# A change to a kernel

A Trainium2 kernel in raw Bass. Each change is traced through the code before it is run; then its result is given, and at the end why.

## The inputs

From the reference program:

~~~python
kernel_name = 'mk_vit_tower_postln_d2_tok_img768_r4_195dc9'
~~~

The reference program's inputs, by name, type and shape:

~~~text
x: float32 [8, 3, 128, 128]
L0_tok_w_patch: float32 [768, 192]
L0_tok_b_patch: float32 [192]
L0_tok_g1: float32 [192]
L0_tok_beta1: float32 [192]
L0_tok_w_qkv: float32 [192, 2304]
L0_tok_w_out: float32 [768, 192]
L0_tok_b_out: float32 [192]
L0_tok_g2: float32 [192]
L0_tok_beta2: float32 [192]
L0_tok_w_ff1: float32 [192, 768]
L0_tok_b_ff1: float32 [768]
L0_tok_w_ff2: float32 [768, 192]
L0_tok_b_ff2: float32 [192]
L0_attn_wq: float32 [4, 192, 192]
L0_attn_wk: float32 [4, 192, 192]
L0_attn_wv: float32 [4, 192, 192]
L0_attn_wo: float32 [4, 192, 192]
L0_attn_w_gate: float32 [192, 768]
L0_attn_w_up: float32 [192, 768]
L0_ffn_v_w: float32 [192]
L0_ffn_v_b: float32 []
L0_ffn_gate_w: float32 [192, 8]
L0_ffn_gate_b: float32 [8]
L0_ffn_w1: float32 [8, 192, 768]
L0_ffn_b1: float32 [8, 768]
L0_ffn_w2: float32 [8, 768, 192]
L0_ffn_b2: float32 [8, 192]
L0_ffn_out_w: float32 [2, 192]
L0_ffn_out_b: float32 [192]
L0_ffn_bk_scale: float32 [192]
L1_attn_log_slope: float32 [12]
L1_attn_Wq: float32 [192, 192]
L1_attn_Wk: float32 [192, 192]
L1_attn_Wv: float32 [192, 192]
L1_attn_Wo: float32 [192, 192]
L1_attn_Wg1: float32 [192, 16]
L1_attn_Wg2: float32 [16, 192]
L1_attn_ln_w: float32 [192]
L1_attn_ln_b: float32 [192]
L1_ffn_moe0_W1: float32 [192, 768]
L1_ffn_moe0_b1: float32 [768]
L1_ffn_moe0_W2: float32 [768, 192]
L1_ffn_moe0_b2: float32 [192]
L1_ffn_A1_W: float32 [5, 192, 768]
L1_ffn_A1_b: float32 [5, 768]
L1_ffn_A2_W: float32 [5, 768, 192]
L1_ffn_A2_b: float32 [5, 192]
L1_ffn_G_W: float32 [6, 192, 2]
L1_ffn_mids: int32 [64]
~~~

## The kernel

This version passes the check below. Parts that the changes do not touch are left out, as marked.

~~~python
from contextlib import ExitStack
import numpy as np
import concourse.bass as bass
from concourse import mybir
F32 = mybir.dt.float32
I32 = mybir.dt.int32
F32R = mybir.dt.float32r
ALU = mybir.AluOpType
ACT = mybir.ActivationFunctionType
AX = mybir.AxisListType
P = 128
B, C, IMG, PATCH = 8, 3, 128, 16
GRID = IMG // PATCH
S = GRID * GRID
T = B * S
NT = T // P
D = 192
DB = D - P
CH = ((0, P), (P, DB))
H = 12
PAIRS = H // 2
DH0 = 64
DH = D // H
MLP = 768
NF = MLP // P
EA = 4
EM = 8
NCLS = 6
NC = NCLS * B
EPS = 1e-5
NEG = -1e30
QK = ((0, 0, P, 0), (1, 0, P, P), (0, P, DB, 2 * P), (1, P, DB, 2 * P + DB))
R_FF1, R_MOE, R_M0, R_A1, R_LNA, R_LNB = 0, NF, NF * 9, NF * 10, NF * 15, NF * 15 + 4
NROWS = R_LNB + 4
WT_BANK = (2, 2, 0, 0)
HT = T // 2
TURNS = ((1, 0), (1, 1), (2, None), (3, None), (4, 0), (4, 1), (5, 0), (5, 1), (6, 0), (6, 1))
def nth(n, g=None):
# ... lines 39 to 44 stand in the diff
def v_bank(e, j):
    return lane(e) if j else 5
TOP_OF = (1, 2, 4, 5)
TURN_OF = {1: 1, 2: 2, 3: 4, 4: 5, 5: 6}
def vit_tower(nc, a, out):
    ctx = ExitStack()
    with ctx:
        def sb(name, shape, dt=F32):
            return ctx.enter_context(nc.sbuf_tensor(name, shape, dt))
        def sem(name):
            return ctx.enter_context(nc.semaphore(name))
        def carve(region):
            at = [0]
            def take(*dims, rows=P):
                n = int(np.prod(dims))
                v = region[0:rows, at[0]:at[0] + n]
                at[0] += n
                assert at[0] <= region.shape[1], at[0]
                names = ["a", "b", "c", "d", "e"][:len(dims)]
                if len(dims) > 1:
                    v = v.rearrange(f"p ({' '.join(names)}) -> p {' '.join(names)}", **dict(zip(names, dims)))
                return v
            return take
        ps = ctx.enter_context(nc.psum_tensor("ps", [P, 8, 512], F32))
        ident = sb("ident", [P, P])
        tok = sb("tok", [P, NT, D])
        xn = sb("xn", [P, NT, D])
        xT = sb("xT", [P, 2, T])
        rowc = sb("rowc", [P, P])
        colc = sb("colc", [P, P])
        bn = sb("bn", [P, NT, 6])
        mv = sb("mv", [P, NT, 2])
        rstd = sb("rstd", [P, NT])
        neghalf = sb("neghalf", [P, NT])
        spare = sb("spare", [P, 2])
        causal = sb("causal", [P, S])
        par_i = sb("par_i", [P, 1], I32)
        parity = sb("parity", [P, 2])
        pair_i = sb("pair_i", [P, 1], I32)
        pair = sb("pair", [P, 2])
        bc = {n: sb("bc_" + n, [P, D]) for n in
              ("b_patch", "b_out", "b_ff2", "ln_w", "ln_b", "m0_b2")}
        gateb = sb("gateb", [P, EM])
        slopes = sb("slopes", [P, H])
        slope = sb("slope", [P, PAIRS])
        dist = sb("dist", [P, S])
        decay = sb("decay", [P, 8, S])
        front = sb("front", [P, 22960])
        wide_at = nc.sbuf_base
        wide = sb("wide", [P, 9216])
        turned_at = nc.sbuf_base
        turned = sb("turned", [P, 9216])
        take = carve(front)
        wqkv = take(2, 3 * H * DH0)
        wout = take(PAIRS, D)
        wpatch = take(2, C, D)
        wff1 = take(2, MLP)
        wff2 = take(NF, D)
        oT0 = take(PAIRS, T)
        qT0 = take(2, T)
        kT0 = take(2, T)
        v0 = take(2, NT, P)
        p0 = take(2, B, S)
        pT0 = take(2, NT, P)
        mx0 = take(2, B)
        v0w = take(NT, 3 * P)
        take = carve(front[:, 9600:])
        xr = take(C, 1024)
        xpT = take(2 * C, T)
        xq = take(C, GRID, P)
        ffh = carve(front[:, 9600 + PAIRS * T:])(NF, T)
        del take
        take = carve(front)
        kb = take(2, B, 2, S), take(2, B // 2, 2, S)
        vz = take(2, NT, PAIRS, 2, 2 * DH)
        qm = take(2, B, 2, S), take(2, B // 2, 2, S)
        gsb = carve(front[:, 2 * 3 * B // 2 * 2 * S * 2 + 2 * NT * PAIRS * 4 * DH:])(NT, D)
        p1 = take(3, PAIRS, 2, S)
        pT1 = take(2, PAIRS, P)
        mx1 = take(2, 2 * PAIRS)
# ... lines 125 to 137 left out
        HALF = 2 * 12 * D
# ... lines 139 to 153 left out
        xs0 = Split(halves[:, HALF:HALF + 4 * T], T, True)
        wqkx = Split(halves[:, 0:HALF], 2 * H * DH0)
# ... lines 156 to 225 left out
        names = """wpatch_in rows_in bcast_in wout_in ff_in raw_in rawg_in small_in
# ... lines 227 to 232 left out
            q0_mm k0_mm v0_mm q0_done k0_done v0_done s0_mm sub0 exp0 p0_done t0_mm pT0_done
# ... lines 234 to 260 left out
        def patch_in(c, half):
            return ps[:, 2 * (c % 2) + half, :].rearrange("p (w hp ph b) -> p ph b hp w", w=4, ph=2, b=B)
        def patch_out(c, half):
            v = xpT[:, 2 * c:2 * c + 2, :].rearrange("p ph (b hp w) -> p ph b hp w", b=B, w=GRID)
            return v[:, :, :, :, 4 * half:4 * half + 4]
        def half(g):
            return slice(0, T) if g is None else slice(HT * g, HT * (g + 1))
# ... lines 268 to 275 left out
        def _(sp):
# ... lines 277 to 293 left out
            for g in range(2):
                w = heads_of(a["w_qkv"], 3, g)
                for dst, rows, m in ((wqkv[:, 0], slice(0, P), 3), (wqkv[0:DB, 1], slice(P, D), 3),
                                     (wqkv[DB:P, 1, 0:(2 + g) * H * DH0], slice(P, D), 2 + g)):
# ... lines 298 to 341 left out
            for e in range(EM):
# ... lines 343 to 345 left out
                for r0, n, at in ((0, P, slice(0, P)), (P, DB, slice(0, DB)), (P, DB, slice(DB, P))):
# ... lines 347 to 354 left out
                    for x in range(5):
                        for c, (r0, n) in enumerate(CH):
                            load(a1w[0:n, x, c], a["a1w"][x, r0:r0 + n], "a_in")
                        load(a2w[:, x], a["a2w"][x].rearrange("(f p) n -> p f n", p=P), "a_in")
                    sp.wait_ge(s["pad_made"], 4)
                    load(a1w[DB:DB + 1, :, 1, :], a["a1b"].rearrange("(o e) f -> o e f", o=1), "a_in")
            for b in range(B):
                if b % 4 < 2:
                    sp.wait_ge(s["fin_ready"], b // 2 + 1 + (b >= B // 2))
                    send(sp, b)
            sp.wait_ge(s["fin_ready"], 5)
            send(sp, B - 1)
            sp.wait_ge(s["out_done"], 16 * (2 * B + 3))
        @block.gpsimd
        def _(pool):
            steps = [0]
            def link(ins):
                steps[0] += 1
                ins.then_inc(s["pool_step"], 1)
                pool.wait_ge(s["pool_step"], steps[0])
            told = {}
            def tell(ins, name):
                told[name] = told.get(name, 0) + 1
                ins.then_inc(s[name], 1)
                pool.wait_ge(s[name], told[name])
            link(pool.memset(ident[:, :], 0.0))
            tell(pool.affine_select(out=ident[:, :], in_=ident[:, :], compare_op=ALU.not_equal, fill=1.0, base=0,
                                    pattern=[[-1, P]], channel_multiplier=1), "ident_made")
            tell(pool.memset(rowc[:, :], 0.0), "rows_zero")
            link(pool.memset(neghalf[:, :], -0.5))
            link(pool.iota(par_i[:, :], pattern=[[0, 1]], base=0, channel_multiplier=1))
            link(pool.iota(pair_i[:, :], pattern=[[0, 1]], base=0, channel_multiplier=1))
            link(pool.memset(causal[:, :], 0.0))
            for h in range(2):
                r = slice(64 * h, 64 * h + 64)
                link(pool.affine_select(out=causal[r], in_=causal[r], compare_op=ALU.is_ge, fill=NEG, base=0,
                                        pattern=[[-1, S]], channel_multiplier=1))
                link(pool.iota(dist[r, :], pattern=[[1, S]], base=0, channel_multiplier=-1,
                               allow_small_or_imprecise_dtypes=True))
            link(pool.memset(lower, 1.0))
            link(pool.affine_select(out=lower, in_=lower, compare_op=ALU.is_gt, fill=0.0, base=0,
                                    pattern=[[1, EM], [-1, EM]], channel_multiplier=0))
            link(pool.memset(alt, -1.0))
            link(pool.memset(alt.rearrange("p (n c) -> p n c", c=2)[:, :, 0], 1.0))
            link(pool.memset(frow, 1.0))
            link(pool.memset(xc, 0.0))
            link(pool.memset(xc[DB:P, 1], 1.0))
            tell(pool.memset(a2bc, 0.0), "consts_made")
            for v in (wqkv[DB:P, 1, 2 * H * DH0:2 * H * DH0 + 3 * P], gw[DB:P, 1, :], vw[DB:P, 1, :], gwc[DB:P, 1, :, :],
                      wvo3[DB:P, 0, 1, :]):
                link(pool.memset(v, 0.0))
            tell(pool.memset(wvo3[DB:P, 1, 1, :], 0.0), "pad_made")
            link(pool.memset(sel, 0.0))
            link(pool.memset(selm, 0.0))
            link(pool.tensor_copy(sel[0:96, 0], ident[0:96, 0:96].rearrange("p (k n) -> p k n", k=3)))
            link(pool.tensor_copy(sel[96:P, 0, :, 0:B], ident[96:P, 96:96 + 3 * B].rearrange("p (k b) -> p k b", k=3)))
            for g in range(3):
                r = slice(32 * g, 32 * g + 32)
                ins = pool.tensor_copy(sel[r, 1, :, B:2 * B],
                                       ident[r, 32 * g:32 * g + 3 * B].rearrange("p (k b) -> p k b", k=3))
                if g < 2:
                    link(ins)
            tell(ins, "sel_made")
            lns = [0]
            def rsqrt(g, rows=P, n=2, first=None):
                lns[0] += 1
                first = 2 * g if first is None else first
                i = slice(first, first + n)
                pool.wait_ge(s["var_ready"], lns[0])
                link(pool.tensor_scalar(rstd[0:rows, i], mv[0:rows, i, 1], EPS, None, ALU.add))
                tell(pool.tensor_tensor(rstd[0:rows, i], rstd[0:rows, i], neghalf[0:rows, i], ALU.pow), "rstd_ready")
            def norm():
                rsqrt(0)
                rsqrt(1)
            def add_bias(name, n):
                pool.wait_ge(s["ln_done"], NT * n)
                if n == 1:
                    pool.wait_ge(s["bcast_in"], 6 * 16)
                for i in range(NT):
                    ins = pool.tensor_tensor(tok[:, i, :], tok[:, i, :], bc[name][:, :], ALU.add)
                tell(ins, "bias_added")
            norm()
            add_bias("b_out", 1)
            pool.wait_ge(s["k0_mm"], PAIRS)
            link(pool.memset(wT[0][DB:P, 1, :], 0.0))
            tell(pool.memset(wT[1][DB:P, 1, :], 0.0), "pad_made")
            norm()
            add_bias("b_ff2", 2)
            pool.wait_ge(s["h_mm"], NF)
            link(pool.memset(wT[2][DB:P, 1, :], 0.0))
            tell(pool.memset(wT[3][DB:P, 1, :], 0.0), "pad_made")
            tell(pool.memset(vz, 0.0), "zeros_made")
            def decay_cut():
                pool.wait_ge(s["decay_exp"], 1)
                for h in range(2):
                    r = slice(64 * h, 64 * h + 64)
                    ins = pool.affine_select(out=decay[r, 0:PAIRS], in_=decay[r, 0:PAIRS], compare_op=ALU.is_ge, fill=0.0, base=0,
                                             pattern=[[0, PAIRS], [1, S]], channel_multiplier=-1)
                    if h == 0:
                        link(ins)
                tell(ins, "decay_done")
            for n in range(EA * NT):
                if n == 11:
                    decay_cut()
                pk = p1[:, n % 3].rearrange("p a m j -> p (a m) j")
                pool.wait_ge(s["sum1_done"], n + 1)
                pool.tensor_tensor(pk, pk, sum1[:, n % 2, :].unsqueeze(2).to_broadcast([P, 2 * PAIRS, S]),
                                   ALU.mult).then_inc(s["p1_done"], 1)
            norm()
            pool.wait_ge(s["chain_in"], 1)
            pool.dma_start(chA[0:8], vrow.rearrange("o (b n) -> o b n", n=S)).then_inc(s["rowmv_in"], 16)
            pool.dma_start(chA[8:16], vrev.rearrange("o (b n) -> o b n", n=S)).then_inc(s["rowmv_in"], 16)
            pool.wait_ge(s["gu_mm"], NT)
            pool.wait_ge(s["silu_done"], NT)
            pool.wait_ge(s["ln_done"], 3 * NT)
            link(pool.memset(wg2[0:DB], 0.0))
            tell(pool.memset(a1w[DB:P, :, 1, :], 0.0), "pad_made")
            pool.wait_ge(s["chain_in"], 2)
            pool.dma_start(chE, chS[8:16]).then_inc(s["chE_in"], 16)
            pool.wait_ge(s["feat_out"], 1)
            for k in range(2):
                pool.dma_start(frow[k:k + 1].rearrange("o (b n) -> o b n", n=S), chF[:, k, :]).then_inc(s["chF_in"], 16)
            pool.wait_ge(s["h_mm"], NF * EM)
            tell(pool.memset(vbd3, 0.0), "zeros_made")
            pool.wait_ge(s["h_mm"], NF * (EM + 1))
            tell(pool.memset(g1T[0:DB], 0.0), "pad_made")
            norm()
            pool.wait_ge(s["xB_mm"], nth(5, 1))
            for i in range(NT):
                ins = pool.tensor_tensor(xn[:, i, :], xn[:, i, :], bc["ln_b"][:, :], ALU.add)
            tell(ins, "bias_added")
            norm()
            pool.wait_ge(s["y_half"], 2)
            tell(pool.memset(hcT, 0.0), "zeros_made")
            norm()
            rsqrt(0)
            rsqrt(0, 96, 1)
            rsqrt(1, n=1)
            rsqrt(1, n=1, first=3)
        @block.scalar
        def _(act):
            for c in range(C):
                act.wait_ge(s["xr_T"], 2 * c + 2)
                act.activation(patch_out(c, 1), patch_in(c, 1), ACT.Copy).then_inc(s["xpT_act"], 1)
            def weights_high(w, raw_w):
                act.activation(w.high, raw_w[:, 0, 0:w.high.shape[1]], ACT.Copy).then_inc(s["wx_hiA"], 1)
                act.activation(w.both, raw_w[:, 1, 0:w.high.shape[1]], ACT.Copy).then_inc(s["wx_hi"], 1)
            def heads_high(g):
                act.wait_ge(wqkv_in[g], 48)
                act.activation(heads_of(wqkx.high, 2, g), heads_of(wqkv[:, 0], 3, g)[:, 0:2],
                               ACT.Copy).then_inc(s["wx_hiA"], 1)
                act.activation(heads_of(wqkx.both, 2, g), heads_of(wqkv[:, 1], 3, g)[:, 0:2],
                               ACT.Copy).then_inc(s["wx_hi"], 1)
                if g == 1:
                    act.activation(wvx.high, heads_of(wqkv[:, 0], 3, g)[:, 2], ACT.Copy)
                    act.activation(wvx.both, heads_of(wqkv[:, 1], 3, g)[:, 2], ACT.Copy).then_inc(s["wv_hi"], 1)
            def tokens_out(n, x, bank, norm=None):
                def out_of(dst, src, c):
                    if norm is None:
                        return act.activation(dst, src, ACT.Copy)
                    r = (R_LNA, R_LNB)[c] + norm
                    return act.activation(dst, src, ACT.Identity, bias=col(r + 1), scale=col(r))
                act.wait_ge(s["xT_mm"], n)
                out_of(xT[:, 0, :], ps[:, bank, :], 0).then_inc(s["xT_act"], 1)
                out_of(x.high, ps[:, bank, :], 0).then_inc(s["xs_hiA"], 1)
                act.wait_ge(s["xT_dve"], n)
                out_of(x.both, ps[:, bank + 1, :], 1).then_inc(s["xs_hi"], 1)
            def part_out(k, g, x, banks, norm=None, both_here=False):
                def out_of(dst, c):
                    src = ps[:, banks[c], 0:dst.shape[1]]
                    if norm is None:
                        return act.activation(dst, src, ACT.Copy)
                    r = (R_LNA, R_LNB)[c] + norm
                    return act.activation(dst, src, ACT.Identity, bias=col(r + 1), scale=col(r))
                act.wait_ge(s["xA_mm"], k)
                out_of(x.high[:, half(g)], 0).then_inc(s["part_hiA"], 1)
                out_of(xT[:, 0, half(g)], 0).then_inc(s["xA_out"], 1)
                if both_here:
                    act.wait_ge(s["xB_mm"], k)
                    out_of(xT[:, 1, half(g)], 1).then_inc(s["xB_out"], 1)
                else:
                    act.wait_ge(s["xB_out"], k)
                out_of(x.both[:, half(g)], 1).then_inc(s["part_hi"], 1)
            heads_high(0)
            def turned_weights(e):
                act.wait_ge(s["wt_mm"], e + 1)
                at0 = WT_BANK[e]
                act.activation(wT[e][:, 0, 0:2 * D], ps[:, at0, 0:2 * D], ACT.Copy)
                act.activation(wT[e][:, 0, 2 * D:3 * D], ps[:, at0 + 1, 0:D], ACT.Copy)
                act.activation(wT[e][0:DB, 1, 2 * D:3 * D], ps[0:DB, at0 + 1, D:2 * D], ACT.Copy)
                if e == 0:
                    act.activation(woT[e][0:96, :, :], ps[0:96, at0 + 3, 0:2 * D].rearrange("p (a b) -> p a b", a=2),
                                   ACT.Copy)
                act.activation(wguT[e][:, 0, :], ps[:, at0 + 4, 0:2 * D], ACT.Copy).then_inc(s["wt_act"], 1)
            act.wait_ge(s["colc_done"], 1)
            part_out(nth(1, 0), 0, xs0, (4, 5), norm=0, both_here=True)
            part_out(nth(1, 1), 1, xs0, (6, 7), norm=0)
            def exp0(hp):
                act.wait_ge(s["sub0"], hp + 1)
                act.activation(p0[:, hp % 2], p0[:, hp % 2], ACT.Exp, scale=DH0 ** -0.5).then_inc(s["exp0"], 1)
            def pT_out(hp):
                act.wait_ge(s["t0_mm"], hp + 1)
                if hp >= 2:
                    act.wait_ge(s["pv0_mm"], hp - 1)
# ... lines 559 to 570 stand in the diff
                    act.wait_ge(s["pv0_mm"], hp - 1)
                act.activation(v0[:, hp % 2].rearrange("p a b -> p (a b)"), ps[:, 2, :],
                               ACT.Copy).then_inc(s["v0_done"], 1)
# ... lines 574 to 581 stand in the diff
                    v0_wide(2 * hp - 4)
                if hp + 1 < PAIRS:
                    q0_out(hp + 1)
                    if hp + 1 < 3:
                        v0_out(hp + 1)
                    elif hp in (2, 3):
                        v0_wide(2 * hp - 3)
                else:
                    act.wait_ge(s["ff_in"], 64)
                    weights_high(wffx, wff1)
                pT_out(hp)
                if hp + 1 < PAIRS:
                    exp0(hp + 1)
                if hp == 0:
                    heads_high(1)
            turned_weights(0)
            part_out(nth(2), None, xs0, (0, 1), norm=2)
            turned_weights(1)
            jobs = [0]
            def hidden(dst, bias0, func, tiles=range(NF)):
                for f in tiles:
                    bank = jobs[0] % 4
                    jobs[0] += 1
                    act.wait_ge(s["h_mm"], jobs[0])
                    act.activation(dst[:, f, :], ps[:, bank, :], func, bias=col(bias0 + f)).then_inc(s["h_act"], 1)
            hidden(ffh, R_FF1, ACT.Gelu)
            act.activation(spare[:, 0:1], neghalf[:, 0:1], ACT.Exp)
            turned_weights(2)
            act.wait_ge(s["xA_mm"], nth(3))
            act.activation(xT[:, 0, :], ps[:, 6, :], ACT.Copy).then_inc(s["xA_out"], 1)
            turned_weights(3)
            def split_by(mask, x, n):
                for y in range(2):
                    ins = act.activation(x[:, :, y, :], n.rearrange("p (b i) -> p b i", i=S), ACT.Copy,
                                         scale=mask[:, y:y + 1])
                return ins
            def qk_out(e, x):
                act.wait_ge(s["qk1_mm"], 3 * e + (1 - x if e >= 1 and x < 2 else x) + 1)
                k = e % 2
                if x == 0:
                    ins = split_by(parity, qm[0][:, k], ps[:, lane(e), :])
                elif x == 1:
                    ins = split_by(pair, kb[0][:, k], ps[:, 5, :])
                else:
                    ins = split_by(parity, qm[1][:, k], ps[:, lane(e), 0:4 * S])
                if x == 2 and e >= 1:
                    ins = split_by(pair, kb[1][:, k], ps[:, lane(e), 4 * S:8 * S])
                ins.then_inc(s["qk1_done"], 1)
            def v_out(e, j):
                act.wait_ge(s["v1_mm"], 2 * e + j + 1)
                if j == 0 and e >= 2:
                    act.wait_ge(s["pv1_mm"], NT * (e - 1))
                own = vz[:, e % 2, 2 * j:2 * j + 2].rearrange("p t a h c -> p (t a) (h c)").rearrange(
                    "p x (g d) -> p x g d", d=DH)[:, :, 0:4:3, :]
                act.activation(own, ps[:, v_bank(e, j), 0:2 * D].rearrange("p (x h d) -> p x h d", h=2, d=DH),
                               ACT.Copy).then_inc(s["v1_done"], 1)
            def fT_out(e):
                act.wait_ge(s["wo1_mm"], TOP_OF[e])
                act.activation(fT[:, e, 0, :], ps[:, 2 if e < EA - 1 else 6, :], ACT.Copy).then_inc(s["fT_top"], 1)
            def fT_ends():
                act.wait_ge(s["wo1_mm"], 3)
                act.activation(fT[:, 0, 1, :], ps[:, 5, :], ACT.Copy).then_inc(s["fT_end"], 1)
            def oT_out(n):
                e, t = divmod(n, NT)
                act.wait_ge(s["pv1_mm"], n + 1)
                if e == EA - 1 and t == 0:
                    act.wait_ge(s["wo1_mm"], 3)
                act.activation(headsT[e][0:96, :, t * P:(t + 1) * P].rearrange("p c (m i) -> p c m i", m=2),
                               ps[0:96, 6:8, 0:P].rearrange("p m (c i) -> p c m i", c=2),
                               ACT.Copy).then_inc(s["oT1_done"], 1)
            def exp1(n):
                act.wait_ge(s["sub1"], n + 1)
                act.activation(p1[:, n % 3], p1[:, n % 3], ACT.Exp, scale=DH ** -0.5).then_inc(s["exp1"], 1)
            def pT1_out(n):
                act.wait_ge(s["t1_mm"], n + 1)
                if n >= 2:
                    act.wait_ge(s["pv1_mm"], n - 1)
                act.activation(pT1[:, n % 2].rearrange("p (a b) c -> p a (b c)", a=2), ps[:, 0:2, 0:3 * P],
                               ACT.Copy).then_inc(s["pT1_done"], 1)
            def fade_out(p):
# ... lines 662 to 666 left out
            def w1_high(e):
# ... lines 668 to 670 left out
                act.activation(w1x[e % 2].high, w1s[:, e % NSLOT, 0], ACT.Copy)
                act.activation(w1x[e % 2].both, w1s[:, e % NSLOT, 1], ACT.Copy).then_inc(s["w1_hi"], 1)
# ... lines 673 to 714 left out
            part_out(nth(4, 0), 0, xs, (7, 6), both_here=True)
            part_out(nth(4, 1), 1, xs, (4, 5))
# ... lines 717 to 736 left out
            for j in range(2):
                part_out(nth(5, j), j, xs, ((6, 5), (7, 2))[j], both_here=j == 0)
                act.wait_ge(s["v3_mm"], j + 1)
                for h in range(2):
                    r = slice(64 * h, 64 * h + 64)
# ... lines 742 to 762 left out
            part_out(nth(6, 0), 0, xs, (4, 5), both_here=True)
            part_out(nth(6, 1), 1, xs, (6, 7))
# ... lines 765 to 786 left out
        def _(dve):
# ... lines 788 to 814 left out
            def part_low(k, g, x, bank=None, norm=None):
                if bank is not None:
                    dst, src = xT[:, 1, half(g)], ps[:, bank, 0:half(g).stop - half(g).start]
# ... lines 818 to 825 left out
                dve.tensor_tensor(x.low[:, half(g)], xT[:, 0, half(g)], x.high[:, half(g)].bitcast(F32), ALU.subtract)
                dve.wait_ge(s["part_hi"], parted(k))
                dve.tensor_tensor(x.lowB[:, half(g)], xT[:, 1, half(g)], x.both[:, half(g)].bitcast(F32),
# ... lines 829 to 836 left out
            def heads_low(g, cols, name):
                dve.wait_ge(s["wx_hiA"], g + 1)
                dve.tensor_tensor(heads_of(wqkx.low, 2, g)[:, :, cols], heads_of(wqkv[:, 0], 3, g)[:, 0:2, cols],
                                  heads_of(wqkx.high.bitcast(F32), 2, g)[:, :, cols], ALU.subtract)
                dve.wait_ge(s["wx_hi"], g + 1)
                dve.tensor_tensor(heads_of(wqkx.both[DB:P], 2, g)[:, :, cols],
                                  heads_of(wqkv[DB:P, 1], 3, g)[:, 0:2, cols],
                                  heads_of(wqkx.both[DB:P].bitcast(F32), 2, g)[:, :, cols],
# ... lines 845 to 883 left out
            heads_low(0, slice(0, P), "wx_first")
            part_low(nth(1, 0), 0, xs0)
            part_low(nth(1, 1), 1, xs0, 7, norm=0)
            heads_low(0, slice(P, 3 * P), "wx_lo")
# ... lines 888 to 890 left out
            def turned_rest(e):
# ... lines 892 to 894 left out
                r = slice(DB * (e % 2), DB * (e % 2) + DB)
# ... lines 896 to 922 left out
            for hp in range(PAIRS):
# ... lines 924 to 930 left out
                if hp == 0:
                    heads_low(1, slice(0, 3 * P), "wx_lo")
# ... lines 933 to 951 left out
            part_low(nth(2), None, xs0, 1, norm=2)
            turned_weights(1)
            dve.wait_ge(s["bcast_in"], 6 * 16)
            for h in range(2):
                r = slice(64 * h, 64 * h + 64)
# ... lines 957 to 964 left out
            dve.wait_ge(s["xB_mm"], nth(3))
            dve.tensor_copy(xT[0:DB, 1, :], ps[0:DB, 7, :]).then_inc(s["xB_out"], 1)
            turned_weights(3)
            def softmax1_in(n):
# ... lines 969 to 973 left out
                for half in range(2):
                    dve.tensor_tensor(p1[:, k, 2 * half:2 * half + 2].rearrange("p a m j -> p m a j"),
                                      ps[:, 3 + half, 0:4 * S].rearrange("p (m a j) -> p m a j", m=2, a=2), mask, ALU.add)
# ... lines 977 to 1037 left out
            part_low(nth(4, 0), 0, xs)
            centre(of(tok), of(xn), 1)
            part_low(nth(4, 1), 1, xs, 5)
# ... lines 1041 to 1138 left out
            for g in range(2):
# ... lines 1140 to 1143 left out
                if g == 1:
                    part_low(nth(5, 0), 0, xs)
                centre(of(tok), of(xn), g)
            part_low(nth(5, 1), 1, xs, 2)
# ... lines 1148 to 1162 left out
            for g in range(2):
                dve.wait_ge(s["e3_mm"], g + 1)
                decayed(g, slice(0, 2), 0)
                decayed(g, slice(0, 2), 1)
                ins = decayed(g, 0, slice(2, 4))
                ins.then_inc(s["e3_done"], 1)
            dve.wait_ge(s["gate3_done"], 1)
            for g in range(2):
                dve.wait_ge(s["pv3_mm"], g + 1)
                at = slice(4 * S * g, 4 * S * (g + 1))
# ... lines 1173 to 1193 left out
            part_low(nth(6, 0), 0, xs)
            part_low(nth(6, 1), 1, xs, 7)
# ... lines 1196 to 1241 left out
            chosen(slice(0, 96), 0, 1)
            chosen(slice(96, P), 0, 0)
            chosen(slice(0, P), 1, 0).then_inc(s["selm_done"], 1)
# ... lines 1245 to 1273 left out
        def _(pe):
# ... lines 1275 to 1282 left out
            def turn_pixels(c):
# ... lines 1284 to 1287 left out
                for half in range(2):
                    for w in range(4):
                        ins = tr(ps[:, 2 * (c % 2) + half, w * P:(w + 1) * P], xq[:, c, 4 * half + w, :])
# ... lines 1291 to 1346 left out
                    for c, (r0, rn) in enumerate(CH):
                        ins = tr(ps[0:rn, bank + c, i * P:(i + 1) * P], x[:, i, r0:r0 + rn])
                    if twice:
                        ins = mm(ps[DB:P, bank + 1, i * P:(i + 1) * P], x[:, i, P:D], ident[:, :], True, True)
                ins.then_inc(s["xT_mm"], 1)
            def turn_part(x, g, normed, banks):
                def place(i):
                    at = i * P - half(g).start
                    return slice(at, at + P)
                for pair in ([0, 1], [2, 3]) if g is None else (tiles_of(g),):
                    last = g is not None or pair[0] == 2
                    for i in pair:
                        pe.wait_ge(s["ln_done"], NT * (normed - 1) + i + 1)
                        ins = tr(ps[:, banks[0], place(i)], x[:, i, 0:P])
                    if last:
                        ins.then_inc(s["xA_mm"], 1)
                    for i in pair:
                        for r in (slice(0, DB), slice(DB, P)):
                            ins = mm(ps[r, banks[1], place(i)], x[:, i, P:D], ident[:, :], True, True)
                    if last:
                        ins.then_inc(s["xB_mm"], 1)
            def part_ready(k):
                pe.wait_ge(s["xA_out"], k)
                pe.wait_ge(s["xB_out"], k)
            def xT_ready(n):
                pe.wait_ge(s["xT_act"], n)
                pe.wait_ge(s["xT_dve"], n)
            keep_busy(9, 3)
            turn_part(xn, 0, 1, (4, 5))
            keep_busy(3, 3)
            turn_part(xn, 1, 1, (6, 7))
            def split_product(o, w, n, x, turn=0, hi="xs_hi", lo="xs_lo"):
                if turn:
                    pe.wait_ge(s[hi], turn)
                mm(o, w.high[:, n], x.high, True, False)
                mm(o, w.low[:, n], x.high, False, False)
                mm(o, w.both[:, n], x.both, False, False)
                if turn:
                    pe.wait_ge(s[lo], turn)
                mm(o, w.high[:, n], x.low, False, False)
                return mm(o, w.both[:, n], x.lowB, False, True)
            def high_half(o, w, n, x, g):
                mm(o, w.high[:, n], x.high[:, half(g)], True, False)
                mm(o, w.low[:, n], x.high[:, half(g)], False, False)
            def both_half(o, w, n, x, g):
                mm(o, w.both[:, n], x.both[:, half(g)], False, False)
            def low_half(o, w, n, x, g):
                mm(o, w.high[:, n], x.low[:, half(g)], False, False)
                return mm(o, w.both[:, n], x.lowB[:, half(g)], False, True)
            def half_product(o, w, n, x, g, turn=0):
                if turn:
                    pe.wait_ge(s["part_hiA"], parted(turn))
                high_half(o, w, n, x, g)
                if turn:
                    pe.wait_ge(s["part_hi"], parted(turn))
                both_half(o, w, n, x, g)
                if turn:
                    pe.wait_ge(s["part_lo"], parted(turn))
                return low_half(o, w, n, x, g)
            def values_in0(hp, tiles=range(NT)):
                pe.wait_ge(wqkv_in[hp // 3], 48)
                if hp >= 1:
                    pe.wait_ge(s["v0_done"], hp)
                at = 2 * H * DH0 + hp * P
                for i in tiles:
                    for c, (r0, n) in enumerate(CH):
                        ins = mm(ps[:, 2, i * P:(i + 1) * P], xT[:, c, i * P:(i + 1) * P], wqkv[:, c, at:at + P],
                                 c == 0, c == 1)
                if tiles[-1] == NT - 1:
                    ins.then_inc(s["v0_mm"], 1)
            def values_wide(i):
                pe.wait_ge(s["wv_lo"], 1)
                pe.wait_ge(s["v0_done"], 3 + i)
                at, o = slice(i * P, (i + 1) * P), ps[:, 2, 0:3 * P]
                mm(o, xs0.high[:, at], wvx.high, True, False)
                mm(o, xs0.high[:, at], wvx.low, False, False)
                mm(o, xs0.both[:, at], wvx.both, False, False)
                mm(o, xs0.low[:, at], wvx.high, False, False)
                mm(o, xs0.lowB[:, at], wvx.both, False, True).then_inc(s["v0_mm"], 1)
            def project0(hp):
# ... lines 1427 to 1442 stand in the diff
                            r = slice(64 * h, 64 * h + 64)
                            ins = mm(ps[64 * g:64 * g + 64, 3 + h, (4 * k + y) * S:(4 * k + y + 1) * S],
                                     qT0[r, k, b * S:(b + 1) * S], kT0[r, k, b * S:(b + 1) * S], True, True)
                ins.then_inc(s["s0_mm"], 1)
            def turn0(hp):
                k = hp % 2
                pe.wait_ge(s["p0_done"], hp + 1)
                if hp >= 1:
                    pe.wait_ge(s["pT0_done"], hp)
                for i in range(NT):
                    ins = tr(ps[:, 5, i * P:(i + 1) * P], p0[:, k, 2 * i:2 * i + 2, :].rearrange("p b j -> p (b j)"))
                ins.then_inc(s["t0_mm"], 1)
            def values0(hp):
                k = hp % 2
                pe.wait_ge(s["pT0_done"], hp + 1)
                pe.wait_ge(s["v0_done"], hp + 1 if hp < 3 else 7)
                if hp >= 1:
                    pe.wait_ge(s["oT0_done"], hp)
                for b in range(B):
                    r = slice(64 * (b % 2), 64 * (b % 2) + 64)
                    g = b // 2 % 2
                    for h in range(2):
                        v = (v0[r, k, b // 2, 64 * h:64 * h + 64] if hp < 3 else
                             v0w[r, b // 2, (hp - 3) * P + 64 * h:(hp - 3) * P + 64 * h + 64])
                        ins = mm(ps[64 * h:64 * h + 64, 6 + b % 2, b // 2 * S:(b // 2 + 1) * S], v,
                                 pT0[r, k, 2 * h + b // 4, 64 * g:64 * g + 64], True, True)
                ins.then_inc(s["pv0_mm"], 1)
            pe.wait_ge(s["pad_made"], 1)
            for g in range(2):
                part_ready(nth(1, g))
                values_in0(0, tiles_of(g))
# ... lines 1474 to 1482 stand in the diff
            for hp in range(PAIRS - 1):
                if hp in (2, 3):
                    values_wide(2 * hp - 4)
                project0(hp + 1)
                if hp + 1 < 3:
                    values_in0(hp + 1)
                elif hp in (2, 3):
                    values_wide(2 * hp - 3)
                turn0(hp)
                scores0(hp + 1)
                values0(hp)
            pe.wait_ge(s["wout_in"], 16)
            pe.wait_ge(s["v0_done"], 7)
            pe.wait_ge(s["sub0"], PAIRS - 1)
            pe.wait_ge(s["oT0_done"], PAIRS - 2)
            for k in range(PAIRS - 2):
                for i in (0, 2, 3):
                    joined0(k, i)
            pe.wait_ge(s["sub0"], PAIRS)
            for k in range(PAIRS - 2):
                joined0(k, 1)
            turn0(PAIRS - 1)
            pe.wait_ge(s["oT0_done"], PAIRS - 1)
            for i in range(2):
                joined0(PAIRS - 2, i)
            values0(PAIRS - 1)
            for i in range(2, NT):
                joined0(PAIRS - 2, i)
            pe.wait_ge(s["oT0_done"], PAIRS)
            for i in range(NT):
                ins = joined0(PAIRS - 1, i)
                if i % 2:
                    ins.then_inc(s["tok_mm"], 1)
            pe.wait_ge(s["tok_done"], 1)
            turn_weights(0)
            pe.wait_ge(s["tok_done"], 2)
            turn_part(xn, None, 2, (0, 1))
            turn_weights(1)
            jobs = [0]
            def up(w, x, tiles=range(NF), turn=0, hi="xs_hi", lo="xs_lo"):
                for f in tiles:
                    if jobs[0] >= 4:
                        pe.wait_ge(s["h_act"], jobs[0] - 3)
                    split_product(ps[:, jobs[0] % 4, :], w, slice(f * P, (f + 1) * P), x,
                                  turn if f == 0 else 0, hi, lo).then_inc(s["h_mm"], 1)
                    jobs[0] += 1
            def up_high(w, x, g, turn):
                pe.wait_ge(s["part_hiA"], parted(turn))
                for f in range(4):
                    at = jobs[0] + f
                    if g == 0:
                        pe.wait_ge(s["h_act"], at - 3)
                    high_half(ps[:, at % 4, half(g)], w, slice(f * P, (f + 1) * P), x, g)
            def up_rest(w, x, g, turn):
                pe.wait_ge(s["part_hi"], parted(turn))
                for f in range(4):
                    both_half(ps[:, (jobs[0] + f) % 4, half(g)], w, slice(f * P, (f + 1) * P), x, g)
                pe.wait_ge(s["part_lo"], parted(turn))
                for f in range(4):
                    ins = low_half(ps[:, (jobs[0] + f) % 4, half(g)], w, slice(f * P, (f + 1) * P), x, g)
                    if g == 1:
                        ins.then_inc(s["h_mm"], 1)
                if g == 1:
                    jobs[0] += 4
            def down(h, w, bank, halves=False, tiles=range(NT), each=False):
                for i in tiles:
                    o = ps[:, 6, 0:D] if each and i == 3 else two_t(bank, i)
                    for f in range(NF):
                        ins = mm(o, h[:, f, i * P:(i + 1) * P], w[:, f, :], f == 0, f == NF - 1)
                    if each:
                        ins.then_inc(s["y_tile"], 1)
                    elif halves and i % 2:
                        ins.then_inc(s["y_half"], 1)
                if not halves and not each:
                    ins.then_inc(s["y_mm"], 1)
            pe.wait_ge(s["ff_in"], 64)
            pe.wait_ge(s["wx_lo"], 3)
            up(wffx, xs0, range(2), nth(2), "part_hi", "part_lo")
            pe.wait_ge(s["wt_act"], 2)
            pe.wait_ge(s["wt_dve"], 2)
            up(wffx, xs0, range(2, NF))
# ... lines 1564 to 1586 left out
            part_ready(nth(3))
# ... lines 1588 to 1623 left out
            def scores1(n):
# ... lines 1625 to 1631 left out
                for c, m in ((0, 0), (0, 1), (1, 0)):
                    for half in range(2):
                        r = slice(DB * half, DB * half + DB)
                        b, at = t if c else 2 * t + m, (2 * c + m) * P
                        ins = mm(ps[:, 3 + half, at:at + P], qm[c][r, e % 2, b].rearrange("p h i -> p (h i)"),
# ... lines 1637 to 1645 left out
            def values1(n):
# ... lines 1647 to 1651 left out
                for c in range(2):
                    for h in range(2):
                        for g in range(3):
                            p = 3 * c + g
                            for m in range(2):
                                r = slice(DB * m, DB * m + DB)
# ... lines 1658 to 1751 left out
            for e in range(EM + 1):
                if e < EM:
                    pe.wait_ge(s["w1_lo"], e + 1)
                    if e == 0:
                        up_high(w1x[0], xs, 0, nth(4, 0))
                        up_rest(w1x[0], xs, 0, nth(4, 0))
                        turn_part(xn, 1, 3, (4, 5))
                        keep_busy(2, 6)
                        up_high(w1x[0], xs, 1, nth(4, 1))
                        up_rest(w1x[0], xs, 1, nth(4, 1))
                        part_ready(nth(4, 1))
# ... lines 1763 to 1789 left out
            def values_in3(j):
                part_ready(nth(5, j))
# ... lines 1792 to 1802 left out
            tail3, q3_at, k3_at = slice(2 * P + DB, 2 * D + 16), slice(0, P), slice(P, 2 * P)
            half_product(ps[0:DB + 16, 3, half(0)], w3x, tail3, xs, 0, turn=nth(5, 0))
            half_product(ps[:, 0, half(0)], w3x, q3_at, xs, 0)
            turn_part(xn, 1, 4, (7, 2))
            half_product(ps[:, 1, half(0)], w3x, k3_at, xs, 0)
            values_in3(1)
            half_product(ps[0:DB + 16, 3, half(1)], w3x, tail3, xs, 1, turn=nth(5, 1)).then_inc(s["gate1_mm"], 1)
            half_product(ps[:, 0, half(1)], w3x, q3_at, xs, 1).then_inc(s["q3_mm"], 1)
            half_product(ps[:, 1, half(1)], w3x, k3_at, xs, 1).then_inc(s["q3_mm"], 1)
            split_product(ps[0:DB, 2, :], w3x, slice(2 * P, 2 * P + DB), xs).then_inc(s["q3_mm"], 1)
# ... lines 1813 to 1818 left out
            for g in range(2):
# ... lines 1820 to 1822 left out
                for b in range(4):
                    for p in range(PAIRS):
                        q, r = divmod(p, 4)
                        k = slice(32 * r, 32 * r + 32)
# ... lines 1827 to 1855 left out
            up_high(wm0x, xs, 0, nth(6, 0))
            turn_part(xn, 1, 5, (6, 7))
            up_rest(wm0x, xs, 0, nth(6, 0))
            up_high(wm0x, xs, 1, nth(6, 1))
            up_rest(wm0x, xs, 1, nth(6, 1))
# ... lines 1861 to 1938 left out
~~~

## The check

Each version is built for the chip and then run in the instruction-level simulator with its race detector on. The run must end, and the outputs must be finite and agree with the reference within bounds. A version can fail by a data race, a semaphore race, a deadlock, NaN or inf, wrong values, a read of memory that it has not written, or a refusal by the build. The simulator fills memory that was never written with NaN and refuses most reads of bytes that still belong to an earlier tile.

## Change 1, to the kernel above

~~~diff
--- before.py
+++ after.py
@@ -39,6 +39,7 @@
     return TURNS.index((n, g)) + 1
 def parted(k):
     return sum(n != 3 for n, _ in TURNS[:k])
+FIRST_BANK = (0, 5)
 GU_BANK = (3, 4, 5, 2)
 def lane(e):
     return 6 if e == 0 else 2
@@ -559,12 +560,17 @@
                 act.activation(pT0[:, hp % 2].rearrange("p a b -> p (a b)"), ps[:, 5, :],
                                ACT.Copy).then_inc(s["pT0_done"], 1)
             def q0_out(hp):
-                act.wait_ge(s["q0_mm"], hp + 1)
+                act.wait_ge(s["q0_mm"], hp + 2)
                 if hp >= 2:
                     act.wait_ge(s["s0_mm"], hp - 1)
                 act.activation(qT0[:, hp % 2, :], ps[:, 0, :], ACT.Copy).then_inc(s["q0_done"], 1)
-                act.wait_ge(s["k0_mm"], hp + 1)
+                act.wait_ge(s["k0_mm"], hp + 2)
                 act.activation(kT0[:, hp % 2, :], ps[:, 1, :], ACT.Copy).then_inc(s["k0_done"], 1)
+            def first_out(g):
+                act.wait_ge(s["q0_mm"], g + 1)
+                act.activation(qT0[:, 0, half(g)], ps[:, FIRST_BANK[g], half(g)], ACT.Copy).then_inc(s["q0_done"], 1)
+                act.wait_ge(s["k0_mm"], g + 1)
+                act.activation(kT0[:, 0, half(g)], ps[:, FIRST_BANK[g] + 1, half(g)], ACT.Copy).then_inc(s["k0_done"], 1)
             def v0_out(hp):
                 act.wait_ge(s["v0_mm"], hp + 1)
                 if hp >= 2:
@@ -574,8 +580,9 @@
             def v0_wide(i):
                 act.wait_ge(s["v0_mm"], 3 + i + 1)
                 act.activation(v0w[:, i, :], ps[:, 2, 0:3 * P], ACT.Copy).then_inc(s["v0_done"], 1)
+            first_out(0)
+            first_out(1)
             v0_out(0)
-            q0_out(0)
             exp0(0)
             for hp in range(PAIRS):
                 if hp in (2, 3):
@@ -1427,16 +1434,17 @@
                 pe.wait_ge(s["wx_lo"], hp // 3 + 1)
                 for m, (made, read) in enumerate((("q0_mm", "q0_done"), ("k0_mm", "k0_done"))):
                     if hp >= 1:
-                        pe.wait_ge(s[read], hp)
+                        pe.wait_ge(s[read], hp + 1)
                     at = m * H * DH0 + hp * P
                     split_product(ps[:, m, :], wqkx, slice(at, at + P), xs0).then_inc(s[made], 1)
             def scores0(hp):
                 k = hp % 2
-                pe.wait_ge(s["q0_done"], hp + 1)
-                pe.wait_ge(s["k0_done"], hp + 1)
                 if hp >= 2:
                     pe.wait_ge(s["sub0"], hp - 1)
                 for y in range(4):
+                    if y == 0 or y == 2 and hp == 0:
+                        pe.wait_ge(s["q0_done"], hp + 2 if hp else 1 + y // 2)
+                        pe.wait_ge(s["k0_done"], hp + 2 if hp else 1 + y // 2)
                     for g in range(2):
                         b = 4 * (y // 2) + 2 * g + y % 2
                         for h in range(2):
@@ -1474,9 +1482,8 @@
                 pe.wait_ge(s["wx_first"], 1)
                 for m, made in enumerate(("q0_mm", "k0_mm")):
                     at = m * H * DH0
-                    ins = half_product(ps[:, m, half(g)], wqkx, slice(at, at + P), xs0, g, turn=0 if m else nth(1, g))
-                    if g == 1:
-                        ins.then_inc(s[made], 1)
+                    half_product(ps[:, FIRST_BANK[g] + m, half(g)], wqkx, slice(at, at + P), xs0, g,
+                                 turn=0 if m else nth(1, g)).then_inc(s[made], 1)
             scores0(0)
             def joined0(k, i):
                 return mm(ps[:, (i + 2) % NT, 0:D], oT0[:, k, i * P:(i + 1) * P], wout[:, k, :], k == 0, k == PAIRS - 1)
~~~

### Trace

1. The hunks, in order.
 - `FIRST_BANK = (0, 5)`: pair 0 of q/k goes to PSUM banks 0,1 for half 0 and 5,6 for half 1.
 - `q0_out`: the waits on `q0_mm` and `k0_mm` rise from hp+1 to hp+2. New `first_out(g)` on ScalarE copies halves of `qT0[:, 0]` and `kT0[:, 0]` and increments `q0_done` and `k0_done`.
 - `q0_out(0)` is replaced by `first_out(0)` and `first_out(1)`, placed ahead of `v0_out(0)`.
 - `project0`: the wait on `s[read]` becomes hp+1. `scores0`: the waits move inside the y loop, split in two for hp = 0.
 - The opening g loop on TensorE increments `q0_mm` and `k0_mm` once per half instead of once in all.

2. Counts on the made side. The opening loop gives `q0_mm` = 1 (g=0) and 2 (g=1), and `k0_mm` the same. `project0(1)` gives 3, `project0(4)` gives 6, `project0(5)` gives 7. `first_out(0)` waits for 1, `first_out(1)` for 2, `q0_out(1)` for 3, `q0_out(3)` for 5, `q0_out(5)` for 7. Every copy in this chain has its own product.

3. Counts on the read side. `q0_done` and `k0_done` are 1 and 2 after the two `first_out` calls, then 3 after `q0_out(1)` and 7 after `q0_out(5)`. `project0(1)` waits for 2 before overwriting banks 0,1, so `first_out(0)` has read them. `project0(3)` waits for 4, which is `q0_out(2)`; `project0(5)` waits for 6, which is `q0_out(4)`. Exact.

4. `scores0`. For hp = 0, y = 0,1 gives b = 0,2,1,3, so columns 0 to 255, the first half, under a wait for 1. y = 2 waits for 2 and y = 2,3 gives b = 4,6,5,7, columns 256 to 511. For hp = 3 the only wait is at y = 0, for 5, which is `q0_out(3)`. Python reads `y == 0 or y == 2 and hp == 0` as intended. The `sub0` wait still precedes the writes of banks 3,4. Bank 4 was last read by ScalarE in `part_out(nth(1, 0), ...)`, ahead of `first_out(0)` in that engine's FIFO, so the wait for 1 covers it.

5. Are banks 5 and 6 free when half 1 is written? `part_out(nth(1, 0), 0, xs0, (4, 5), norm=0, both_here=True)` reads bank 5 twice on ScalarE; `part_out(nth(1, 1), 1, xs0, (6, 7), norm=0)` reads bank 6 twice, the second read giving `xA_out` = 2. TensorE runs `part_ready(nth(1, 1))`, waiting `xA_out` ≥ 2, before the g = 1 products. The Trainium skill's PSUM page states that the ScalarE queue is strict FIFO, so the bank 5 reads lie before that increment too. VectorE's read there is of bank 7 only. Closed.

6. Are banks 5 and 6 released in time? `turn0(0)` writes bank 5 after `p0_done` ≥ 1. That follows from pair 0's full scores, whose y = 2 products wait `q0_done` ≥ 2 and `k0_done` ≥ 2, so both `first_out(1)` reads are over. `values0(0)` writes banks 6,7 later in TensorE order. The `first_mm` clear of bank 5 meets no open group.

7. Operands and stall. `first_out` copies PSUM to SBUF on ScalarE, 256 fp32 on 128 partitions, which is legal. `qT0` starts at element 12672 of `front`, shared with `xpT`; the patch products precede all of this in TensorE order, and matmuls complete in program order. ScalarE reaches `first_out` only after both `part_out` calls, and TensorE needs nothing later from ScalarE before `q0_mm` = 2. No cycle.

8. Other users of the renumbered semaphores. The GpSimd block has `pool.wait_ge(s["k0_mm"], PAIRS)`, then `link(pool.memset(wT[0][DB:P, 1, :], 0.0))` and the same for `wT[1]`. PAIRS is 6. Before the change `k0_mm` reached 6 only at the end of `project0(5)`, the last read of the q/k weights. Now 6 is reached at the end of `project0(4)`, and this line is not in the diff. Does anything else hold the memset back? Before it stand `norm()`, which needs the first layer norm's `var_ready`, and `add_bias("b_out", 1)`, which needs `ln_done` ≥ 4 and `bcast_in`. All are early events. So the memset is released one pair too soon.

9. Does that matter? Still to run on TensorE after `k0_mm` = 6 are `values_wide(3)` (hp = 3 puts it behind `project0(4)`) and `project0(5)`. They read `xs0`, `wvx` and `wqkx`. The placement of `wT` is in left-out lines. The printed lines give size evidence: `wT[e]` is used as 2 × 576 = 1152 words per partition, four make 4608, and `HALF = 2 * 12 * D` is 4608, the span of `wqkx = Split(halves[:, 0:HALF], 2 * H * DH0)`. A pad memset for `wT` has no data reason to wait for the key products; such a wait fits reuse of memory they read. The second pair waits likewise on `h_mm` ≥ NF, when the feed-forward's up products end.

10. Testing that on one layout, with `wT` laid from the start of that span: `wT[0][:, 1, :]` is words 576 to 1151. Were the first third `high`, `project0(5)` would read words 640 to 767 of it on all 128 partitions. The memset writes partitions 64 to 127. That overlaps, with no wait between GpSimd's write and TensorE's read. The exact offset is not printed, so the overlap is inferred.

11. Could a later wait order it? `pad_made` orders consumers after the memset, not the memset after `project0(5)`. The real fill in `turned_weights(0)` waits `wt_mm`, which comes after the attention. Nothing orders the pair.

12. Weighing. The new banks, halves and handshakes all close. The stale `PAIRS` threshold on `k0_mm` does not: the memsets become unordered with the last projection's reads. The race detector should report this before zeroed weights show as wrong values. A pass remains possible only if `wT[0]` and `wT[1]` share nothing with the operands of step 9. The forecast is a data race.

Verdict before the run: it fails with a data race (chance of passing: 9 in 100).

### Result

The version failed with a data race.

~~~text
RaceCondition: Single-core race (core 0)
READ(halves_49) without proper synchronization with prior op WRITE(turned) which is Pool instruction #46, but this READ is only synchronized with Pool instructions through #41.
Prior Instruction I-316 :  PL Memset wait:S[k0_mm]>=6 out=[dt.float32@turned_set+591936:[[9216, 64], [1, 576]]] mode=Const constant=0  update:S[pool_step]++1
Current Instruction I-2704 :  PE Matmult out=[dt.float32@ps_set:[[4096, 128], [1, 512]]] in=[dt.float32r@halves_49_set+4608:[[9216, 128], [1, 512]], dt.float32r@halves_49_set+2176:[[9216, 128], [1, 128]]] start_tensor_calc=False stop_tensor_calc=False tile_size=(128, 128) tile_position=(0, 0) 
~~~

## Trying a fix

Step 8 found it: Pool memset I-316 still waits `k0_mm` >= 6. Its words 2112 to 2687 cover PE's read of words 2176 to 2303 in I-2704, pair 5's q columns. The threshold must become seven; no other printed wait on the renumbered semaphores is stale.

~~~diff
--- before.py
+++ after.py
@@ -437,5 +437,5 @@
             norm()
             add_bias("b_out", 1)
-            pool.wait_ge(s["k0_mm"], PAIRS)
+            pool.wait_ge(s["k0_mm"], PAIRS + 1)
             link(pool.memset(wT[0][DB:P, 1, :], 0.0))
             tell(pool.memset(wT[1][DB:P, 1, :], 0.0), "pad_made")
~~~

`project0(5)` makes `k0_mm` seven with its last product, so both `wT` memsets again follow all reads of `wqkx`, as before the change. The count is reachable: two halves and five whole pairs, needing no `pad_made` beyond the first. No semaphore gains an increment. The remaining risk is a stale wait on a renumbered semaphore in a left-out line, or a new overlap on banks 5 and 6; the printed handshakes close there, so a pass is likely. Chance of passing: 88 in 100.

The patched version passed the check.

The run confirms that waiting for the seventh increment orders both memsets behind the last reads of `wqkx`, and it showed no fault in the new handshakes on banks 5 and 6; the patched version was not run on a chip. The patch cures the fault and keeps the whole change. It gives up no overlap that the earlier kernel had, since that kernel released the memsets at the same point. The printed lines show no other place to mend.

## Why change 1 failed

A memory reuse keyed to a count must wait for the last read of that memory, so an increment added ahead of that read raises the threshold that stands for it. The rule is in the code: before the change the sixth increment ended `project0(5)`, and the Trainium skill's TensorE page has matmuls completing in program order, so that one wait protected all of its reads.

A chip could be harmed: the skill's overview says engines run in parallel, ordered only through semaphores, so weights can be zeroed before they are read (not run).

The trace in hindsight. The forecast was right, by the true cause. Step 8 decided it, by recounting a `k0_mm` wait outside the diff. Step 9 rested on sizes because the placement of `wT` is left out, and step 10 on an assumed offset, so its word ranges were conditional; the message gives other ranges. The result settles that doubt: the regions do overlap. The patched version, which keeps the split halves and changes one count, also bears out in simulation the closings of steps 2 to 7; it settles nothing about a chip.

To carry over. When a change adds increments to a semaphore, recount every wait on it in every engine's block, including those outside the diff that use it to release memory for reuse.
